# Four-deep th store ring, a longer unrolled pipeline head, and new block orders on the scalar and pool engines

A Trainium2 kernel in raw Bass, reviewed for correctness before it was run.

## The reference

~~~python
import numpy as np
import jax
import jax.numpy as jnp
def _softmax(x, axis=-1):
    return jax.nn.softmax(x, axis=axis)
def _gelu(x):
    return jax.nn.gelu(x, approximate=True)
def _silu(x):
    return jax.nn.silu(x)
def _sigmoid(x):
    return jax.nn.sigmoid(x)
def _layernorm(x, axis=-1, eps=1e-5):
    m = jnp.mean(x, axis=axis, keepdims=True)
    v = jnp.var(x, axis=axis, keepdims=True)
    return (x - m) / jnp.sqrt(v + eps)
def _scatter_add(tgt, idx, src, axis=0):
    return tgt.at[idx].add(src)
def _segment_sum(src, seg, n):
    return jax.ops.segment_sum(src, seg, n)
kernel_name = 'mk_metaformer_d1_conv_nchw128_348d61'
def setup_inputs(seed: int = 0):
    np.random.seed(seed)
    _w = jnp.asarray
    def _rec_inputs():
        import jax
        import jax.numpy as jnp
        _gk = jax.random.key(seed)
        x = -0.000125 + 0.9999 * jax.random.normal(jax.random.fold_in(_gk, 1), (16, 128, 128, 128), jnp.float32)
        return x
    x = _rec_inputs()
    def _L0_conv_setup():
        import jax, jax.numpy as jnp
        import numpy as np
        HEADS = 4
        DIM_HEAD = 32
        DIM = 128
        HIDDEN = HEADS * DIM_HEAD
        key = jax.random.key(seed)
        k1, k2, k3, k4 = jax.random.split(key, 4)
        b, c, h, w = (16, DIM, 128, 128)
        x = jax.random.normal(k1, (b, c, h, w), dtype=jnp.float32)
        w_qkv = jax.random.normal(k2, (HIDDEN * 3, DIM), dtype=jnp.float32) * (1.0 / np.sqrt(DIM))
        w_out = jax.random.normal(k3, (DIM, HIDDEN), dtype=jnp.float32) * (1.0 / np.sqrt(HIDDEN))
        b_out = jax.random.normal(k4, (DIM,), dtype=jnp.float32) * 0.01
        g = jnp.ones((DIM,), dtype=jnp.float32)
        return {'x': x, 'w_qkv': w_qkv, 'w_out': w_out, 'b_out': b_out, 'g': g}
    _L0_conv_all = _L0_conv_setup()
    _L0_conv_in = {k: v for k, v in _L0_conv_all.items() if k in ('w_qkv', 'w_out', 'b_out', 'g', )}
    del _L0_conv_all
    def _L0_ffn_setup():
        import jax, jax.numpy as jnp
        import numpy as np
        BN_EPS = 1e-05
        key = jax.random.key(seed)
        k1, k2, k3 = jax.random.split(key, 3)
        B, T, I, H = (64, 2048, 128, 128)
        x = jax.random.normal(k1, (B, T, I), dtype=jnp.float32)
        W = jax.random.normal(k2, (H, I), dtype=jnp.float32) * (1.0 / np.sqrt(I))
        V = jnp.linalg.qr(jax.random.normal(k3, (H, H), dtype=jnp.float32))[0]
        gamma = jnp.ones((H,), dtype=jnp.float32)
        beta = jnp.zeros((H,), dtype=jnp.float32)
        return {'x': x, 'W': W, 'V': V, 'gamma': gamma, 'beta': beta}
    _L0_ffn_all = _L0_ffn_setup()
    _L0_ffn_in = {k: v for k, v in _L0_ffn_all.items() if k in ('W', 'V', 'gamma', 'beta', )}
    del _L0_ffn_all
    return {
        "x": x,
        "L0_conv_w_qkv": _L0_conv_in["w_qkv"],
        "L0_conv_w_out": _L0_conv_in["w_out"],
        "L0_conv_b_out": _L0_conv_in["b_out"],
        "L0_conv_g": _L0_conv_in["g"],
        "L0_ffn_W": _L0_ffn_in["W"],
        "L0_ffn_V": _L0_ffn_in["V"],
        "L0_ffn_gamma": _L0_ffn_in["gamma"],
        "L0_ffn_beta": _L0_ffn_in["beta"],
    }
def reference(x, L0_conv_w_qkv, L0_conv_w_out, L0_conv_b_out, L0_conv_g, L0_ffn_W, L0_ffn_V, L0_ffn_gamma, L0_ffn_beta):
    import jax
    import jax.numpy as jnp
    def _L0_conv_ref(x, w_qkv, w_out, b_out, g):
        import jax, jax.numpy as jnp
        import numpy as np
        HEADS = 4
        DIM_HEAD = 32
        DIM = 128
        HIDDEN = HEADS * DIM_HEAD
        b, c, h, w = x.shape
        n = h * w
        scale = DIM_HEAD ** (-0.5)
        qkv = jnp.einsum('bcxy,oc->boxy', x, w_qkv)
        q, k, v = jnp.split(qkv, 3, axis=1)
        rs = lambda t: t.reshape(b, HEADS, DIM_HEAD, n)
        q, k, v = (rs(q), rs(k), rs(v))
        q = jax.nn.softmax(q, axis=-2) * scale
        k = jax.nn.softmax(k, axis=-1)
        v = v / n
        context = jnp.einsum('bhdn,bhen->bhde', k, v)
        out = jnp.einsum('bhde,bhdn->bhen', context, q)
        out = out.reshape(b, HIDDEN, h, w)
        out = jnp.einsum('bcxy,oc->boxy', out, w_out) + b_out[None, :, None, None]
        mean = jnp.mean(out, axis=1, keepdims=True)
        var = jnp.var(out, axis=1, keepdims=True)
        return (out - mean) * jax.lax.rsqrt(var + 1e-05) * g[None, :, None, None]
    def _L0_ffn_ref(x, W, V, gamma, beta):
        import jax, jax.numpy as jnp
        import numpy as np
        BN_EPS = 1e-05
        B, T, H = (x.shape[0], x.shape[1], W.shape[0])
        Wx = jnp.einsum('bti,hi->bth', x, W)
        flat = Wx.reshape(B * T, H)
        mean = jnp.mean(flat, axis=0)
        var = jnp.var(flat, axis=0)
        Wx = ((flat - mean) * jax.lax.rsqrt(var + BN_EPS) * gamma + beta).reshape(B, T, H)
        Vt = V.T
        def step(yt, wx_t):
            yt = jax.nn.sigmoid(wx_t + yt @ Vt)
            return (yt, yt)
        y0 = jnp.zeros((B, H), dtype=Wx.dtype)
        _, ys = jax.lax.scan(step, y0, jnp.swapaxes(Wx, 0, 1))
        return jnp.swapaxes(ys, 0, 1)
    def _gn(v, G=32, eps=1e-5):
        B_, C_, H_, W_ = v.shape
        g = v.reshape(B_, G, C_ // G, H_, W_)
        m = jnp.mean(g, axis=(2, 3, 4), keepdims=True)
        s = jnp.var(g, axis=(2, 3, 4), keepdims=True)
        return ((g - m) / jnp.sqrt(s + eps)).reshape(v.shape)
    def _ln_c(v, eps=1e-6):
        m = jnp.mean(v, axis=1, keepdims=True)
        s = jnp.var(v, axis=1, keepdims=True)
        return (v - m) / jnp.sqrt(s + eps)
    def _ln_t(v, eps=1e-5):
        m = jnp.mean(v, axis=-1, keepdims=True)
        s = jnp.var(v, axis=-1, keepdims=True)
        return (v - m) / jnp.sqrt(s + eps)
    def _to_tokens(v):
        B_, C_, H_, W_ = v.shape
        return v.reshape(B_, C_, H_ * W_).transpose(0, 2, 1)
    def _from_tokens(t, like):
        B_, C_, H_, W_ = like.shape
        return t.transpose(0, 2, 1).reshape(B_, C_, H_, W_)
    x = x + _L0_conv_ref(_ln_c(x), L0_conv_w_qkv, L0_conv_w_out, L0_conv_b_out, L0_conv_g)
    t = _to_tokens(x)
    t = t + _L0_ffn_ref(_ln_t(t), L0_ffn_W, L0_ffn_V, L0_ffn_gamma, L0_ffn_beta)
    x = _from_tokens(t, x)
    return x
_drawn_inputs = setup_inputs
def setup_inputs(seed=0):
    import zlib
    import numpy as np
    out = dict(_drawn_inputs(seed))
    spreads = {'L0_conv_g': (1.0, 0.2), 'L0_ffn_gamma': (1.0, 0.6), 'L0_ffn_beta': (0.0, 0.556)}
    factors = {'L0_conv_w_qkv': 8.0, 'L0_conv_w_out': 8.0}
    for name, (base, spread) in spreads.items():
        noise = np.random.default_rng([zlib.crc32(name.encode()), seed]).standard_normal(out[name].shape)
        drawn = base * np.exp(spread * noise) if base else spread * noise
        out[name] = jnp.asarray(drawn.astype(out[name].dtype))
    for name, factor in factors.items():
        out[name] = (out[name] * factor).astype(out[name].dtype)
    return out
~~~

## The kernel before

This version passed the check below.

Parts that the change does not touch are left out, as marked.

~~~python
import numpy as np
import concourse.bass as bass
from concourse import mybir
from contextlib import ExitStack
F32 = mybir.dt.float32
I32 = mybir.dt.int32
ALU = mybir.AluOpType
ACT = mybir.ActivationFunctionType
AX = mybir.AxisListType.X
C = 128
HEADS = 4
DH = C // HEADS
CH = 512
TL = CH // 128
SEG = 1024
SG = 4
ST = CH // SG
T = 64
TH = T // 2
GS = 4
NG = T // GS
RING = 2
CONTRACT = 1.01
HEAD = 8
def build(nc, x, w_qkv, w_out, b_out, g, W, V, gamma, beta, out):
    B, _, N = x.shape
    NC = N // CH
    J = N // SEG
    NB = SEG // T
    COLS = B * J
    CC = COLS // 2
    TOK = B * N
    assert NC >= 16 and J % SG == 0 and SEG // ST == 8 and ST == 2 * T and NC % 4 == 0 and NC > HEAD and B >= 2 and NB % 2 == 0 and CC * GS <= 512 and RING * GS <= T
    x1_s = nc.dram_tensor("x1_scratch", (NB, C, COLS, T), F32).ap()
    th_s = nc.dram_tensor("th_scratch", (2 * NB, C, COLS, TH), F32).ap()
    x_v = x.rearrange("b c (m s n) -> b c m s n", s=SG, n=SEG)
    with ExitStack() as ctx:
        def sem(name):
            return ctx.enter_context(nc.semaphore(name))
        def sb(name, shape, dt=F32, stack=ctx):
            return stack.enter_context(nc.sbuf_tensor(name, shape, dt))
        bank = [ctx.enter_context(nc.psum_tensor(f"bank{i}", [C, 512], F32)) for i in range(8)]
        ident = sb("ident", [C, C])
        VT = sb("VT", [C, C])
        WzT = sb("WzT", [C, C])
        zbias = sb("zbias", [C, 1])
        y = [sb(f"y{c}", [C, RING, GS, CC]) for c in range(2)]
        y_start = [sb(f"y_start{c}", [C, CC]) for c in range(2)]
# ... lines 49 to 53 left out
        xT_ps, x_bn, x_mv, x_var, x_rstd, x_mr, stat, ln = (
            sem(s) for s in ("xT_ps", "x_bn", "x_mv", "x_var", "x_rstd", "x_mr", "stat", "ln"))
        xh_ps, xh_sb, k_ps, kc_max, k_max, ek_sb, ekT_ps, ekT_sb, g_ps, z_upd, g_upd = (
            sem(s) for s in ("xh_ps", "xh_sb", "k_ps", "kc_max", "k_max", "ek_sb", "ekT_ps", "ekT_sb", "g_ps", "z_upd", "g_upd"))
        q_ps, q_max, q_sub, q_exp, q_tot, q_rec, q_nrm, qh_ps, qh_sb = (
            sem(s) for s in ("q_ps", "q_max", "q_sub", "q_exp", "q_tot", "q_rec", "q_nrm", "qh_ps", "qh_sb"))
        q_kept = [sem(f"q_kept{i}") for i in range(2)]
        img_init, img_rz, gs_sb, gT_ps, gT_sb, ctx_ps, ctx_sb, m_ps, m_sb = (
            sem(s) for s in ("img_init", "img_rz", "gs_sb", "gT_ps", "gT_sb", "ctx_ps", "ctx_sb", "m_ps", "m_sb"))
        x2_in = [sem(f"x2_in{i}") for i in range(4)]
        q_in = [sem(f"q_in{i}") for i in range(4)]
        o_ps, o_sq, o_var, o_rstd, o_nrm, on_ps, x1_sb, x1T_ps, s_bn, s_mv, s_var, s_rstd, thT_sb, gram_ps, th_ps, th_sb = (
            sem(s) for s in ("o_ps", "o_sq", "o_var", "o_rstd", "o_nrm", "on_ps", "x1_sb", "x1T_ps", "s_bn", "s_mv", "s_var",
                             "s_rstd", "thT_sb", "gram_ps", "th_ps", "th_sb"))
        x1_st = [sem(f"x1_st{i}") for i in range(4)]
        th_st = [sem(f"th_st{i}") for i in range(2)]
        bn_c, bn_ps, bn_var, bn_veps, bn_rstd, bn_w, bn_wps, bn_done = (
            sem(s) for s in ("bn_c", "bn_ps", "bn_var", "bn_veps", "bn_rstd", "bn_w", "bn_wps", "bn_done"))
        settled = {e.engine: sem(f"settled_{n}") for n, e in (("sp", nc.sync), ("pool", nc.gpsimd), ("dve", nc.vector))}
        th_in = [sem(f"th_in{h}") for h in range(2)]
        x1_in = [sem(f"x1_in{p}") for p in range(2)]
        out_st = [sem(f"out_st{p}") for p in range(2)]
        start_ok = [sem(f"start_ok{c}") for c in range(2)]
        z_done = sem("z_done")
        pre_ps = [sem(f"pre_ps{c}") for c in range(2)]
        y_sb = [sem(f"y_sb{c}") for c in range(2)]
        slot_free = [sem(f"slot_free{c}") for c in range(2)]
        a = ExitStack()
        def sa(name, shape, dt=F32):
            return sb(name, shape, dt, a)
        wqkv_in = sa("wqkv_in", [C, 3, C])
# ... lines 85 to 92 left out
        WT = sa("WT", [C, C])
# ... lines 94 to 112 left out
        Z = sa("Z", [C, 1])
        G = sa("G", [C, C])
        Gs = sa("Gs", [C, C])
        GT = sa("GT", [C, C])
        ctxT = sa("ctxT", [C, C])
        MT = sa("MT", [C, C])
# ... lines 119 to 123 left out
        q_inv = sa("q_inv", [C, 2, TL * HEADS])
        qhT = sa("qhT", [C, 2, CH])
        qh = sa("qh", [C, 2, CH])
        q_image = sa("q_image", [C, N])
        x2in = sa("x2in", [C, 4, CH])
        qin = sa("qin", [C, 4, CH])
        sq = sa("sq", [C, 2, CH])
        ssq = sa("ssq", [C, 2, TL])
        orstd = sa("orstd", [C, 2, TL])
        onT = sa("onT", [C, 2, CH])
        s6 = sa("s6", [C, TL, 6])
        smv = sa("smv", [C, 2, TL, 2])
        srstd = sa("srstd", [C, 2, TL])
        thT = sa("thT", [C, 2, TL, C + 1])
        x1o = sa("x1o", [C, 4, CH])
        tho = sa("tho", [C, 2, CH])
        cov = sa("cov", [C, C + 1])
        Wz = sa("Wz", [C, C])
        gram = bank[0]
        xT_b = [bank[1], bank[2]]
        xh_b, k_b, q_b, tr_b, ekT_b = bank[3], bank[4], bank[5], bank[6], bank[7]
        o_b, on_b, x1T_b, th_b = [bank[1], bank[2]], bank[3], [bank[4], bank[5]], bank[6]
        def settle(eng):
            eng.sem_inc(settled[eng.engine], 1)
        class Step:
            def __init__(self, b, s, k=None):
                self.b, self.s, self.k = b, s, k
            def has(self, lag):
                if self.k is None:
                    return 0 <= self.s - lag < NC
                assert self.s >= lag
# ... lines 155 to 159 left out
            def slot(self, lag, ring):
                return (self.s - lag) % ring
            def in_slot(self, lag, ring):
                c = (self.s - lag) // ring + 1
                return self.b * (NC // ring) + (c if self.k is None else c + self.k * (4 // ring))
# ... lines 165 to 178 left out
        SWEEP = NB * NG
        zero_col = [yb[:].rearrange("p (b j) -> p b j", j=J) for yb in y_start]
        def scan_dma(sp):
            sp.wait_ge(bn_done, 1)
            sp.dma_start(th_t[0][:], th_s[2 * NB - 2]).then_inc(th_in[0], 16)
            sp.dma_start(th_t[1][:], th_s[2 * NB - 1]).then_inc(th_in[1], 16)
            sweeps = sp.value_load(n_sweeps[0:1, 0:1], min_val=1, max_val=J)
            with sp.Fori(0, sweeps) as w:
                def load_th(blk, h):
                    sp.wait_ge(z_done, w * 2 * NB + 2 * blk + h + 1)
                    sp.dma_start(th_t[h][:], th_s[bass.ds(2 * blk + h, 1)].rearrange("o c s t -> (o c) s t")).then_inc(th_in[h], 16)
                def load_x1(blk, p):
                    sp.dma_start(x1_t[p][:], x1_s[bass.ds(blk, 1)].rearrange("o c s t -> (o c) s t")).then_inc(x1_in[p], 16)
                def store(blk, p):
                    for c in range(2):
                        sp.wait_ge(slot_free[c], w * SWEEP + blk * NG + NG + RING)
                        settle(sp)
                    src = x1_t[p][:].rearrange("c (b j) t -> c b j t", j=J)
# ... lines 197 to 217 left out
                for p in range(2):
                    sp.wait_ge(out_st[p], (stores + NB // 2) * 16 * B)
                    settle(sp)
        def scan_tensor(pe):
            def block_steps(group, halves, start):
                def z_piece(g, u, c):
                    if g * GS + u in (0, TH) and c == 0:
                        pe.wait_ge(th_in[g * GS // TH], 16 * halves)
                    tt = g * GS + u
                    i = pe.matmul(z_b[c][g % 2][:, u * CC:(u + 1) * CC], WzT[:],
# ... lines 228 to 231 left out
                for u in range(GS):
                    for c in range(2):
                        if u == 0 and start is None:
                            pe.wait_ge(y_sb[c], group * GS - GS)
                        z_piece(0, u, c)
                for g in range(NG):
                    for u in range(GS):
                        for c in range(2):
# ... lines 240 to 242 left out
                            else:
                                pe.wait_ge(y_sb[c], (group + g) * GS + u)
                                last = y[c][:, (g if u else g - 1) % RING, (u - 1) % GS, :]
                            pe.matmul(z_b[c][g % 2][:, u * CC:(u + 1) * CC], VT[:], last, start=False, stop=(u == GS - 1),
# ... lines 247 to 258 left out
        def scan_scalar(act):
            def block_steps(group, used):
                for g in range(NG):
                    for u in range(GS):
                        for c in range(2):
                            act.wait_ge(pre_ps[c], (group + g) * GS + u + 1)
                            if u == 0 and used is not None:
                                act.wait_ge(slot_free[c], used + g + 1)
# ... lines 267 to 274 left out
        def scan_vector(dve):
# ... lines 276 to 279 left out
            with dve.Fori(0, sweeps) as w:
                for c in range(2):
                    dve.wait_ge(y_sb[c], (w * SWEEP + NG) * GS)
                    ends = y[c][:, RING - 1, GS - 1, :].rearrange("p (b j) -> p b j", j=J)
                    dve.tensor_copy(zero_col[c][:, :, 1:J], ends[:, :, 0:J - 1]).then_inc(start_ok[c], 1)
                with dve.Fori(0, NB // 2) as k:
                    for p in range(2):
                        dve.wait_ge(x1_in[p], (w * (NB // 2) + k + 1) * 16)
                        for g in range(NG):
                            for c in range(2):
                                dve.wait_ge(y_sb[c], (w * SWEEP + (2 * k + p) * NG + NG + g + 1) * GS)
                                dst = x1_t[p][:, c * CC:(c + 1) * CC, g * GS:(g + 1) * GS]
                                dve.tensor_tensor(dst, dst, y[c][:, g % RING, :, :].rearrange("p u s -> p s u"),
                                                  ALU.add).then_inc(slot_free[c], 1)
        block = ctx.enter_context(nc.Block())
        @block.sync
        def _(sp):
# ... lines 297 to 307 left out
            def load_a1(b, m, i):
                sp.dma_start(xin[:, i % 4, :].rearrange("c (s n) -> c s n", n=ST), chunk(b, m, i)).then_inc(x_in[i % 4], 16)
            def load_x2(b, m, i):
                sp.dma_start(x2in[:, i % 4, :].rearrange("c (s n) -> c s n", n=ST), chunk(b, m, i)).then_inc(x2_in[i % 4], 16)
            def load_q(m, i):
                sp.dma_start(qin[:, i % 4, :], q_image[:, bass.ds((8 * m + i) * CH, CH)]).then_inc(q_in[i % 4], 16)
            def store_x1(b, m, i):
                nb = ST // T
                sp.wait_ge(x1_sb, b * NC + 8 * m + i + 1)
                sp.dma_start(x1_s[i * nb:(i + 1) * nb, :, bass.ds(b * J + SG * m, SG), :].rearrange("k c s t -> c k (s t)"),
                             x1o[:, i % 4, :].rearrange("c (k w) -> c k w", k=nb)).then_inc(x1_st[i % 4], 16)
            def store_th(b, m, i):
                nb = ST // TH
                sp.wait_ge(th_sb, b * NC + 8 * m + i + 1)
                sp.dma_start(th_s[i * nb:(i + 1) * nb, :, bass.ds(b * J + SG * m, SG), :].rearrange("k c s t -> c k (s t)"),
                             tho[:, i % 2, :].rearrange("c (k w) -> c k w", k=nb)).then_inc(th_st[i % 2], 16)
            def one_image(b, first, last):
                E = NC // 8
                L = NC // 4
                def turn1(m, i):
                    sp.wait_ge(xT_ps, b * NC + 8 * m + i + 1)
                    load_a1(b, m, i + 4)
                with sp.Fori(0, E - 1) as m:
                    for i in range(8):
                        turn1(m, i)
                for i in range(4):
                    turn1(E - 1, i)
                for i in range(4):
                    load_x2(b, 0, i)
                if not first:
                    for u in range(4):
                        sp.wait_ge(x1_st[u], b * L * 16)
                        settle(sp)
                    for u in range(2):
                        sp.wait_ge(th_st[u], b * L * 32)
                        settle(sp)
                for u in range(2):
                    sp.wait_ge(q_kept[u], (b + 1) * L * 32)
                    settle(sp)
                for i in range(4):
                    load_q(0, i)
                if not last:
                    for i in range(4):
                        load_a1(b + 1, 0, i)
                def turn2(m, i, th=True, ahead=True):
                    if ahead:
                        sp.wait_ge(o_ps, b * NC + 8 * m + i + 1)
                        load_q(m, i + 4)
                    if th:
                        store_th(b, m - (i < 4), (i - 4) % 8)
# ... lines 358 to 364 left out
                        for i in range(8):
                            turn2(m, i)
                for i in range(8):
                    turn2(E - 1, i, ahead=i < 4)
                for i in range(4, 8):
                    store_th(b, E - 1, i)
            for i in range(4):
                load_a1(0, 0, i)
            one_image(0, True, B == 1)
            if B > 2:
                with sp.Fori(1, B - 1) as b:
                    one_image(b, False, False)
            one_image(B - 1, False, True)
            for u in range(4):
                sp.wait_ge(x1_st[u], B * NC * 4)
            for u in range(2):
                sp.wait_ge(th_st[u], B * NC * 8)
            scan_dma(sp)
        @block.tensor
        def _(pe):
            pe.wait_ge(w_in, 8 * 16)
            pe.wait_ge(ident_ok, 1)
            srcs = [wqkv_in[:, 0, :], wqkv_in[:, 1, :], wqkv_in[:, 2, :], wout_in[:]]
            for i, s in enumerate(srcs):
                pe.transpose(bank[1][:, i * C:(i + 1) * C], s, ident[:]).then_inc(wT_ps, 1)
            for i, s in enumerate([W_in[:], V_in[:]]):
                pe.transpose(bank[2][:, i * C:(i + 1) * C], s, ident[:]).then_inc(wT_ps, 1)
            pe.wait_ge(wT_sb, 6)
            pe.matmul(bank[3][:, 0:C], VT[:], VT[:], start=True, stop=True).then_inc(wT_ps, 1)
            pe.wait_ge(cert, 1)
            pe.transpose(bank[3][0:1, C:2 * C], small[:, 0:1], ident[:]).then_inc(wT_ps, 1)
            pe.matmul(gram[:, 0:C + 1], zeros[:, 0:C], zeros[:], start=True, stop=False, skip_group_check=True)
            pe.wait_ge(setup, 1)
            with pe.Fori(0, B) as b:
                def step(S):
                    if S.has(0):
                        pe.wait_ge(x_in[S.slot(0, 4)], 16 * S.in_slot(0, 4))
                        if S.has(2):
                            pe.wait_ge(ln, S.upto(2))
# ... lines 404 to 406 left out
                    if S.has(2):
# ... lines 408 to 411 left out
                        if S.has(3):
                            pe.wait_ge(q_sub, S.upto(3))
                        for t in range(TL):
                            i = pe.matmul(q_b[:, t * C:(t + 1) * C], xh[:, S.slot(2, 2), t * C:(t + 1) * C], WqT[:], start=True, stop=True)
# ... lines 416 to 429 left out
                    if S.has(3):
                        pe.wait_ge(ekT_sb, S.upto(3))
                        if S.has(4):
                            pe.wait_ge(qh_sb, S.upto(4))
                        for t in range(TL):
                            i = pe.matmul(tr_b[:, 0:C], ekT[:, S.slot(3, 2), t * C:(t + 1) * C], xhT[:, S.slot(3, 4), t, :],
                                          start=(t == 0), stop=(t == TL - 1))
                        i.then_inc(g_ps, 1)
                    if S.has(2):
                        pe.wait_ge(ek_sb, S.upto(2))
                        if S.has(3):
                            pe.wait_ge(ekT_sb, S.upto(3))
                        for t in range(TL):
                            i = pe.transpose(ekT_b[:, t * C:(t + 1) * C], ek[:, S.slot(2, 2), t * C:(t + 1) * C], ident[:])
                        i.then_inc(ekT_ps, 1)
                image(pe, b, step, A1_DEPTH)
                pe.wait_ge(qh_sb, (b + 1) * NC)
                pe.wait_ge(q_sub, (b + 1) * NC)
                pe.wait_ge(ekT_sb, (b + 1) * NC)
                pe.wait_ge(gs_sb, b + 1)
                pe.transpose(tr_b[:, 0:C], Gs[:], ident[:]).then_inc(gT_ps, 1)
# ... lines 451 to 455 left out
                def step2(S):
# ... lines 457 to 463 left out
                    if S.has(0):
                        pe.wait_ge(q_in[S.slot(0, 4)], 16 * S.in_slot(0, 4))
                        for t in range(TL):
                            i = pe.matmul(o_b[S.slot(0, 2)][:, t * C:(t + 1) * C], qin[:, S.slot(0, 4), t * C:(t + 1) * C], MT[:],
                                          start=True, stop=True)
                        i.then_inc(o_ps, 1)
                    if S.has(3):
                        pe.wait_ge(x1_sb, S.upto(3))
                        if S.has(5):
                            pe.wait_ge(thT_sb, S.upto(5))
                        for t in range(TL):
                            i = pe.transpose(x1T_b[S.slot(3, 2)][:, t * C:(t + 1) * C], x1o[:, S.slot(3, 4), t * C:(t + 1) * C], ident[:])
                        i.then_inc(x1T_ps, 1)
                    if S.has(5):
                        pe.wait_ge(thT_sb, S.upto(5))
                        for t in range(TL):
                            i = pe.matmul(gram[:, 0:C + 1], thT[:, S.slot(5, 2), t, 0:C], thT[:, S.slot(5, 2), t, :], start=False, stop=False,
# ... lines 481 to 487 left out
                image(pe, b, step2, A2_DEPTH)
                pe.wait_ge(th_sb, (b + 1) * NC)
            pe.wait_ge(bn_c, 1)
            pe.matmul(bank[1][:, 0:C + 1], WT[:], cov[:], start=True, stop=True).then_inc(bn_ps, 1)
            pe.wait_ge(bn_w, 1)
            pe.transpose(bank[2][:, 0:C], Wz[:], ident[:]).then_inc(bn_wps, 1)
            pe.wait_ge(bn_done, 1)
            scan_tensor(pe)
        @block.scalar
        def _(act):
            act.wait_ge(wT_ps, 6)
            for i, d in enumerate([WqT[:], WkT[:], WvT[:], WoT[:]]):
                act.copy(d, bank[1][:, i * C:(i + 1) * C]).then_inc(wT_sb, 1)
            for i, d in enumerate([WT[:], VT[:]]):
                act.copy(d, bank[2][:, i * C:(i + 1) * C]).then_inc(wT_sb, 1)
            with act.Fori(0, B) as b:
                def step(S):
                    if S.has(3):
                        act.wait_ge(q_sub, S.upto(3))
                        act.activation(qs[:, S.slot(3, 4), :], qs[:, S.slot(3, 4), :], ACT.Exp).then_inc(q_exp, 1)
                    if S.has(3):
                        act.wait_ge(ekT_ps, S.upto(3))
                        if S.has(5):
                            act.wait_ge(g_ps, S.upto(5))
                        act.copy(ekT[:, S.slot(3, 2), :], ekT_b[:]).then_inc(ekT_sb, 1)
                    if S.has(1):
                        act.wait_ge(stat, S.upto(1))
                        if S.has(5):
                            act.wait_ge(g_ps, S.upto(5))
                        p = S.slot(1, 2)
                        for t in range(TL):
                            i = act.activation(xhT[:, S.slot(1, 4), t, :], xT_b[p][:, t * C:(t + 1) * C], ACT.Identity,
                                               bias=nmr[:, p, t:t + 1], scale=rstd[:, p, t:t + 1])
                        i.then_inc(ln, 1)
                    if S.has(4):
                        act.wait_ge(qh_ps, S.upto(4))
                        if S.has(6):
                            act.wait_ge(q_kept[S.slot(6, 2)], 16 * S.in_slot(6, 2))
                        act.copy(qh[:, S.slot(4, 2), :], tr_b[:]).then_inc(qh_sb, 1)
                    if S.has(2):
                        act.wait_ge(k_max, S.upto(2))
                        if S.has(6):
                            act.wait_ge(g_upd, S.upto(6))
                        a4, p = S.slot(2, 4), S.slot(2, 2)
                        act.activation(alpha[:, a4:a4 + 1], nmax[:, 1 - p:2 - p], ACT.Exp, bias=nmax[:, p:p + 1], scale=-1.0)
                        if S.has(4):
                            act.wait_ge(ekT_ps, S.upto(4))
                        act.activation(ek[:, p, :], k_b[:], ACT.Exp, bias=nmax[:, p:p + 1],
                                       accum_out=zc[:, a4:a4 + 1]).then_inc(ek_sb, 1)
                    if S.has(1):
                        act.wait_ge(xh_ps, S.upto(1))
                        if S.has(3):
                            act.wait_ge(q_ps, S.upto(3))
                        act.copy(xh[:, S.slot(1, 2), :], xh_b[:]).then_inc(xh_sb, 1)
                    if S.has(4):
                        act.wait_ge(qh_sb, S.upto(4))
                        act.dma_start(q_image[:, bass.ds(S.local(4) * CH, CH)], qh[:, S.slot(4, 2), :]).then_inc(q_kept[S.slot(4, 2)], 16)
                image(act, b, step, A1_DEPTH)
                act.wait_ge(gT_ps, b + 1)
                act.copy(GT[:], tr_b[:, 0:C]).then_inc(gT_sb, 1)
                def step2(S):
                    if S.has(6):
                        act.wait_ge(th_ps, S.upto(6))
                        if S.has(8):
                            act.wait_ge(th_st[S.slot(8, 2)], 16 * S.in_slot(8, 2))
                        act.copy(tho[:, S.slot(6, 2), :].rearrange("c (k h s t) -> c k h s t", h=2, s=SG, t=TH),
                                 th_b[:].rearrange("c (k s h t) -> c k h s t", h=2, s=SG, t=TH)).then_inc(th_sb, 1)
                    if S.has(1):
                        act.wait_ge(o_rstd, S.upto(1))
                        if S.has(3):
                            act.wait_ge(on_ps, S.upto(3))
                        p = S.slot(1, 2)
                        for t in range(TL):
                            i = act.activation(onT[:, p, t * C:(t + 1) * C], o_b[p][:, t * C:(t + 1) * C], ACT.Copy,
                                               scale=orstd[:, p, t:t + 1])
                        i.then_inc(o_nrm, 1)
                    if S.has(0):
                        act.wait_ge(o_ps, S.upto(0))
                        if S.has(2):
                            act.wait_ge(o_var, S.upto(2))
                        p = S.slot(0, 2)
# ... lines 569 to 574 left out
        def _(pool):
# ... lines 576 to 580 left out
            with pool.Fori(0, B) as b:
                def step(S):
                    if S.has(0):
                        p = S.slot(0, 2)
                        pool.wait_ge(x_mv, S.upto(0))
                        settle(pool)
                        pool.tensor_scalar(veps[:, 0, :], mv[:, p, :, 1], 1e-6, None, ALU.add).then_inc(x_var, 1)
                        if S.has(2):
                            pool.wait_ge(ln, S.upto(2))
                        pool.wait_ge(x_var, S.upto(0))
                        pool.tensor_tensor(rstd[:, p, :], veps[:, 0, :], minus_half[:], ALU.pow).then_inc(x_rstd, 1)
                        pool.wait_ge(x_rstd, S.upto(0))
                        pool.tensor_tensor(mr[:], mv[:, p, :, 0], rstd[:, p, :], ALU.mult).then_inc(x_mr, 1)
                        pool.wait_ge(x_mr, S.upto(0))
                        settle(pool)
                        pool.tensor_scalar(nmr[:, p, :], mr[:], -1.0, None, ALU.mult).then_inc(stat, 1)
                    if S.has(3):
                        pool.wait_ge(q_rec, S.upto(3))
                        if S.has(5):
                            pool.wait_ge(qh_ps, S.upto(5))
                        pool.tensor_tensor(qhT[:, S.slot(3, 2), :].rearrange("q (h d) -> q h d", d=DH),
                                           qs[:, S.slot(3, 4), :].rearrange("q (h d) -> q h d", d=DH),
                                           q_inv[:, S.slot(3, 2), :].unsqueeze(2).to_broadcast([C, TL * HEADS, DH]),
                                           ALU.mult).then_inc(q_nrm, 1)
                image(pool, b, step, A1_DEPTH)
                def step2(S):
                    if S.has(0):
                        p = S.slot(0, 2)
                        pool.wait_ge(o_sq, S.upto(0))
                        if S.has(1):
                            pool.wait_ge(o_rstd, S.upto(1))
                        settle(pool)
                        pool.tensor_scalar(veps[:, 1, :], ssq[:, p, :], 1.0 / C, 1e-5, ALU.mult, ALU.add).then_inc(o_var, 1)
                        if S.has(2):
                            pool.wait_ge(o_nrm, S.upto(2))
                        pool.wait_ge(o_var, S.upto(0))
                        pool.tensor_tensor(orstd[:, p, :], veps[:, 1, :], minus_half[:], ALU.pow).then_inc(o_rstd, 1)
                    if S.has(4):
                        p = S.slot(4, 2)
                        pool.wait_ge(s_mv, S.upto(4))
                        if S.has(5):
                            pool.wait_ge(s_rstd, S.upto(5))
                        settle(pool)
                        pool.tensor_scalar(veps[:, 2, :], smv[:, p, :, 1], 1e-5, None, ALU.add).then_inc(s_var, 1)
                        if S.has(6):
                            pool.wait_ge(thT_sb, S.upto(6))
                        pool.wait_ge(s_var, S.upto(4))
                        pool.tensor_tensor(srstd[:, p, :], veps[:, 2, :], minus_half[:], ALU.pow).then_inc(s_rstd, 1)
                image(pool, b, step2, A2_DEPTH)
            pool.wait_ge(bn_var, 1)
            pool.tensor_scalar(small[:, 13:14], small[:, 9:10], 1e-5, None, ALU.add).then_inc(bn_veps, 1)
            pool.wait_ge(bn_veps, 1)
            pool.tensor_tensor(small[:, 10:11], small[:, 13:14], minus_half[:, 0:1], ALU.pow).then_inc(bn_rstd, 1)
        @block.vector
        def _(dve):
            step_n = [0]
            def chain(ins):
                step_n[0] += 1
                ins.then_inc(dve_chain, 1)
                dve.wait_ge(dve_chain, step_n[0])
            chain(dve.memset(head_mask[:], 0.0))
            for h in range(HEADS):
                dve.memset(head_mask[h * DH:(h + 1) * DH, h * DH:(h + 1) * DH], 1.0)
# ... lines 644 to 653 left out
            dve.wait_ge(wT_ps, 7)
            dve.tensor_reduce(small[:, 0:1], bank[3][:, 0:C], AX, ALU.add, apply_absolute_value=True).then_inc(cert, 1)
            dve.wait_ge(wT_ps, 8)
            chain(dve.tensor_reduce(cert_row[:, 0:1], bank[3][0:1, C:2 * C], AX, ALU.max))
            chain(dve.tensor_scalar(cert_row[:, 1:2], cert_row[:, 0:1], CONTRACT, None, ALU.is_le))
            dve.tensor_scalar(n_sweeps[:], cert_row[:, 1:2], float(1 - J), float(J), ALU.mult, ALU.add).then_inc(setup, 1)
            with dve.Fori(0, B) as b:
                dve.memset(nmax[:, 1:2], 3e38).then_inc(img_init, 1)
                dve.memset(Z[:], 0.0).then_inc(img_init, 1)
                dve.memset(G[:], 0.0).then_inc(img_init, 1)
                def step(S):
# ... lines 665 to 679 left out
                    if S.has(2):
# ... lines 681 to 692 left out
                        if S.has(3):
                            dve.wait_ge(q_sub, S.upto(3))
                        qv = q_b[:].rearrange("q (h d) -> q h d", d=DH)
                        dve.tensor_reduce(q_mx[:], qv, AX, ALU.max).then_inc(q_max, 1)
                    if S.has(3):
                        a4 = S.slot(3, 4)
                        dve.wait_ge(q_exp, S.upto(3))
                        if S.has(4):
                            dve.wait_ge(q_rec, S.upto(4))
                        dve.tensor_reduce(q_sum[:], qs[:, a4, :].rearrange("q (h d) -> q h d", d=DH), AX, ALU.add).then_inc(q_tot, 1)
                        dve.wait_ge(ek_sb, S.upto(3))
                        if S.has(4):
                            dve.wait_ge(z_upd, S.upto(4))
                        dve.scalar_tensor_tensor(Z[:], Z[:], alpha[:, a4:a4 + 1], zc[:, a4:a4 + 1],
                                                 ALU.mult, ALU.add).then_inc(z_upd, 1)
                        dve.wait_ge(q_tot, S.upto(3))
                        if S.has(5):
                            dve.wait_ge(q_nrm, S.upto(5))
                        dve.reciprocal(q_inv[:, S.slot(3, 2), :], q_sum[:]).then_inc(q_rec, 1)
                        dve.wait_ge(g_ps, S.upto(3))
                        if S.has(4):
                            dve.wait_ge(g_upd, S.upto(4))
                        dve.scalar_tensor_tensor(G[:], G[:], alpha[:, a4:a4 + 1], tr_b[:, 0:C],
                                                 ALU.mult, ALU.add).then_inc(g_upd, 1)
                    if S.has(2):
                        dve.wait_ge(q_max, S.upto(2))
                        if S.has(6):
                            dve.wait_ge(q_nrm, S.upto(6))
                        dve.tensor_tensor(qs[:, S.slot(2, 4), :].rearrange("q (h d) -> q h d", d=DH), qv,
                                          q_mx[:].unsqueeze(2).to_broadcast([C, TL * HEADS, DH]), ALU.subtract).then_inc(q_sub, 1)
                image(dve, b, step, A1_DEPTH)
                dve.wait_ge(z_upd, (b + 1) * NC)
                dve.reciprocal(small[:, 5:6], Z[:]).then_inc(img_rz, 1)
                dve.wait_ge(img_rz, b + 1)
                dve.wait_ge(g_upd, (b + 1) * NC)
                dve.tensor_scalar(Gs[:], G[:], small[:, 5:6], DH ** -0.5 / N, ALU.mult, ALU.mult).then_inc(gs_sb, 1)
                dve.wait_ge(ctx_ps, b + 1)
                dve.tensor_tensor(ctxT[:], tr_b[:, C:2 * C], head_mask[:], ALU.mult).then_inc(ctx_sb, 1)
                dve.wait_ge(m_ps, b + 1)
                dve.tensor_tensor(MT[:], tr_b[:, 0:C], bias_rows[:], ALU.add).then_inc(m_sb, 1)
                def step2(S):
                    if S.has(5):
                        p = S.slot(5, 2)
                        dve.wait_ge(s_rstd, S.upto(5))
                        if S.has(7):
                            dve.wait_ge(th_ps, S.upto(7))
                        for t in range(TL):
                            i = dve.tensor_scalar(thT[:, p, t, 0:C], x1T_b[p][:, t * C:(t + 1) * C], smv[:, p, t, 0:1],
                                                  srstd[:, p, t:t + 1], ALU.subtract, ALU.mult)
                        i.then_inc(thT_sb, 1)
                    if S.has(2):
                        u = S.slot(2, 4)
                        dve.wait_ge(on_ps, S.upto(2))
                        dve.wait_ge(x2_in[u], 16 * S.in_slot(2, 4))
                        if S.has(6):
                            dve.wait_ge(x1T_ps, S.upto(6))
                            dve.wait_ge(x1_st[u], 16 * S.in_slot(6, 4))
                        x1_v = x1o[:, u, :].rearrange("c (k s t) -> c k s t", s=SG, t=T)
                        on_v, x2_v = (a.rearrange("c (s k t) -> c k s t", s=SG, t=T) for a in (on_b[:], x2in[:, u, :]))
# ... lines 752 to 755 left out
                    if S.has(3):
                        p = S.slot(3, 2)
                        dve.wait_ge(x1T_ps, S.upto(3))
                        if S.has(4):
                            dve.wait_ge(s_mv, S.upto(4))
                        for t in range(TL):
                            i = dve.bn_stats(s6[:, t, :], x1T_b[p][:, t * C:(t + 1) * C])
                        i.then_inc(s_bn, 1)
                        if S.has(5):
                            dve.wait_ge(thT_sb, S.upto(5))
                        dve.wait_ge(s_bn, S.upto(3))
                        settle(dve)
                        for t in range(TL):
                            i = dve.bn_aggr(smv[:, p, t, :], s6[:, t, :])
                        i.then_inc(s_mv, 1)
                image(dve, b, step2, A2_DEPTH)
            dve.wait_ge(gram_ps, B * NC)
# ... lines 773 to 787 left out
_INS = ["x", "L0_conv_w_qkv", "L0_conv_w_out", "L0_conv_g", "L0_conv_b_out", "L0_ffn_W", "L0_ffn_V", "L0_ffn_gamma", "L0_ffn_beta"]
def program(nc, shapes):
    t = {n: nc.dram_tensor(f"in_{n}", s, F32, kind="ExternalInput").ap() for n, s in shapes.items()}
    out = nc.dram_tensor("out", shapes["x"], F32, kind="ExternalOutput").ap()
# ... lines 792 to 803 left out
~~~

## The change

The th staging buffer `tho` and its store semaphores `th_st` grow from two slots to four, so the scalar engine's copy of a chunk waits for the store four chunks back instead of two. The longer reach (lag 10) needs a longer statically unrolled head, so `HEAD` goes from 8 to 12 and the assertion follows. In the first sweep the scalar engine normalises the newest chunk before it does the older chunks' exp and transpose copy. In the second sweep the pool engine computes the token rstd of the older chunk before the output rstd of the newest one.

~~~diff
--- before.py
+++ after.py
@@ -20,18 +20,18 @@
 GS = 4
 NG = T // GS
 RING = 2
 CONTRACT = 1.01
-HEAD = 8
+HEAD = 12
 def build(nc, x, w_qkv, w_out, b_out, g, W, V, gamma, beta, out):
     B, _, N = x.shape
     NC = N // CH
     J = N // SEG
     NB = SEG // T
     COLS = B * J
     CC = COLS // 2
     TOK = B * N
-    assert NC >= 16 and J % SG == 0 and SEG // ST == 8 and ST == 2 * T and NC % 4 == 0 and NC > HEAD and B >= 2 and NB % 2 == 0 and CC * GS <= 512 and RING * GS <= T
+    assert NC > HEAD and J % SG == 0 and SEG // ST == 8 and ST == 2 * T and NC % 4 == 0 and B >= 2 and NB % 2 == 0 and CC * GS <= 512 and RING * GS <= T
     x1_s = nc.dram_tensor("x1_scratch", (NB, C, COLS, T), F32).ap()
     th_s = nc.dram_tensor("th_scratch", (2 * NB, C, COLS, TH), F32).ap()
     x_v = x.rearrange("b c (m s n) -> b c m s n", s=SG, n=SEG)
     with ExitStack() as ctx:
@@ -65,9 +65,9 @@
         o_ps, o_sq, o_var, o_rstd, o_nrm, on_ps, x1_sb, x1T_ps, s_bn, s_mv, s_var, s_rstd, thT_sb, gram_ps, th_ps, th_sb = (
             sem(s) for s in ("o_ps", "o_sq", "o_var", "o_rstd", "o_nrm", "on_ps", "x1_sb", "x1T_ps", "s_bn", "s_mv", "s_var",
                              "s_rstd", "thT_sb", "gram_ps", "th_ps", "th_sb"))
         x1_st = [sem(f"x1_st{i}") for i in range(4)]
-        th_st = [sem(f"th_st{i}") for i in range(2)]
+        th_st = [sem(f"th_st{i}") for i in range(4)]
         bn_c, bn_ps, bn_var, bn_veps, bn_rstd, bn_w, bn_wps, bn_done = (
             sem(s) for s in ("bn_c", "bn_ps", "bn_var", "bn_veps", "bn_rstd", "bn_w", "bn_wps", "bn_done"))
         settled = {e.engine: sem(f"settled_{n}") for n, e in (("sp", nc.sync), ("pool", nc.gpsimd), ("dve", nc.vector))}
         th_in = [sem(f"th_in{h}") for h in range(2)]
@@ -135,9 +135,9 @@
         smv = sa("smv", [C, 2, TL, 2])
         srstd = sa("srstd", [C, 2, TL])
         thT = sa("thT", [C, 2, TL, C + 1])
         x1o = sa("x1o", [C, 4, CH])
-        tho = sa("tho", [C, 2, CH])
+        tho = sa("tho", [C, 4, CH])
         cov = sa("cov", [C, C + 1])
         Wz = sa("Wz", [C, C])
         gram = bank[0]
         xT_b = [bank[1], bank[2]]
@@ -319,9 +319,9 @@
             def store_th(b, m, i):
                 nb = ST // TH
                 sp.wait_ge(th_sb, b * NC + 8 * m + i + 1)
                 sp.dma_start(th_s[i * nb:(i + 1) * nb, :, bass.ds(b * J + SG * m, SG), :].rearrange("k c s t -> c k (s t)"),
-                             tho[:, i % 2, :].rearrange("c (k w) -> c k w", k=nb)).then_inc(th_st[i % 2], 16)
+                             tho[:, i % 4, :].rearrange("c (k w) -> c k w", k=nb)).then_inc(th_st[i % 4], 16)
             def one_image(b, first, last):
                 E = NC // 8
                 L = NC // 4
                 def turn1(m, i):
@@ -336,11 +336,9 @@
                     load_x2(b, 0, i)
                 if not first:
                     for u in range(4):
                         sp.wait_ge(x1_st[u], b * L * 16)
-                        settle(sp)
-                    for u in range(2):
-                        sp.wait_ge(th_st[u], b * L * 32)
+                        sp.wait_ge(th_st[u], b * L * 16)
                         settle(sp)
                 for u in range(2):
                     sp.wait_ge(q_kept[u], (b + 1) * L * 32)
                     settle(sp)
@@ -376,10 +374,9 @@
                     one_image(b, False, False)
             one_image(B - 1, False, True)
             for u in range(4):
                 sp.wait_ge(x1_st[u], B * NC * 4)
-            for u in range(2):
-                sp.wait_ge(th_st[u], B * NC * 8)
+                sp.wait_ge(th_st[u], B * NC * 4)
             scan_dma(sp)
         @block.tensor
         def _(pe):
             pe.wait_ge(w_in, 8 * 16)
@@ -501,25 +498,25 @@
             for i, d in enumerate([WT[:], VT[:]]):
                 act.copy(d, bank[2][:, i * C:(i + 1) * C]).then_inc(wT_sb, 1)
             with act.Fori(0, B) as b:
                 def step(S):
+                    if S.has(1):
+                        act.wait_ge(stat, S.upto(1))
+                        if S.has(5):
+                            act.wait_ge(g_ps, S.upto(5))
+                        p = S.slot(1, 2)
+                        for t in range(TL):
+                            i = act.activation(xhT[:, S.slot(1, 4), t, :], xT_b[p][:, t * C:(t + 1) * C], ACT.Identity,
+                                               bias=nmr[:, p, t:t + 1], scale=rstd[:, p, t:t + 1])
+                        i.then_inc(ln, 1)
                     if S.has(3):
                         act.wait_ge(q_sub, S.upto(3))
                         act.activation(qs[:, S.slot(3, 4), :], qs[:, S.slot(3, 4), :], ACT.Exp).then_inc(q_exp, 1)
                     if S.has(3):
                         act.wait_ge(ekT_ps, S.upto(3))
                         if S.has(5):
                             act.wait_ge(g_ps, S.upto(5))
                         act.copy(ekT[:, S.slot(3, 2), :], ekT_b[:]).then_inc(ekT_sb, 1)
-                    if S.has(1):
-                        act.wait_ge(stat, S.upto(1))
-                        if S.has(5):
-                            act.wait_ge(g_ps, S.upto(5))
-                        p = S.slot(1, 2)
-                        for t in range(TL):
-                            i = act.activation(xhT[:, S.slot(1, 4), t, :], xT_b[p][:, t * C:(t + 1) * C], ACT.Identity,
-                                               bias=nmr[:, p, t:t + 1], scale=rstd[:, p, t:t + 1])
-                        i.then_inc(ln, 1)
                     if S.has(4):
                         act.wait_ge(qh_ps, S.upto(4))
                         if S.has(6):
                             act.wait_ge(q_kept[S.slot(6, 2)], 16 * S.in_slot(6, 2))
@@ -547,11 +544,11 @@
                 act.copy(GT[:], tr_b[:, 0:C]).then_inc(gT_sb, 1)
                 def step2(S):
                     if S.has(6):
                         act.wait_ge(th_ps, S.upto(6))
-                        if S.has(8):
-                            act.wait_ge(th_st[S.slot(8, 2)], 16 * S.in_slot(8, 2))
-                        act.copy(tho[:, S.slot(6, 2), :].rearrange("c (k h s t) -> c k h s t", h=2, s=SG, t=TH),
+                        if S.has(10):
+                            act.wait_ge(th_st[S.slot(10, 4)], 16 * S.in_slot(10, 4))
+                        act.copy(tho[:, S.slot(6, 4), :].rearrange("c (k h s t) -> c k h s t", h=2, s=SG, t=TH),
                                  th_b[:].rearrange("c (k s h t) -> c k h s t", h=2, s=SG, t=TH)).then_inc(th_sb, 1)
                     if S.has(1):
                         act.wait_ge(o_rstd, S.upto(1))
                         if S.has(3):
@@ -603,8 +600,19 @@
                                            q_inv[:, S.slot(3, 2), :].unsqueeze(2).to_broadcast([C, TL * HEADS, DH]),
                                            ALU.mult).then_inc(q_nrm, 1)
                 image(pool, b, step, A1_DEPTH)
                 def step2(S):
+                    if S.has(4):
+                        p = S.slot(4, 2)
+                        pool.wait_ge(s_mv, S.upto(4))
+                        if S.has(5):
+                            pool.wait_ge(s_rstd, S.upto(5))
+                        settle(pool)
+                        pool.tensor_scalar(veps[:, 2, :], smv[:, p, :, 1], 1e-5, None, ALU.add).then_inc(s_var, 1)
+                        if S.has(6):
+                            pool.wait_ge(thT_sb, S.upto(6))
+                        pool.wait_ge(s_var, S.upto(4))
+                        pool.tensor_tensor(srstd[:, p, :], veps[:, 2, :], minus_half[:], ALU.pow).then_inc(s_rstd, 1)
                     if S.has(0):
                         p = S.slot(0, 2)
                         pool.wait_ge(o_sq, S.upto(0))
                         if S.has(1):
@@ -614,19 +622,8 @@
                         if S.has(2):
                             pool.wait_ge(o_nrm, S.upto(2))
                         pool.wait_ge(o_var, S.upto(0))
                         pool.tensor_tensor(orstd[:, p, :], veps[:, 1, :], minus_half[:], ALU.pow).then_inc(o_rstd, 1)
-                    if S.has(4):
-                        p = S.slot(4, 2)
-                        pool.wait_ge(s_mv, S.upto(4))
-                        if S.has(5):
-                            pool.wait_ge(s_rstd, S.upto(5))
-                        settle(pool)
-                        pool.tensor_scalar(veps[:, 2, :], smv[:, p, :, 1], 1e-5, None, ALU.add).then_inc(s_var, 1)
-                        if S.has(6):
-                            pool.wait_ge(thT_sb, S.upto(6))
-                        pool.wait_ge(s_var, S.upto(4))
-                        pool.tensor_tensor(srstd[:, p, :], veps[:, 2, :], minus_half[:], ALU.pow).then_inc(s_rstd, 1)
                 image(pool, b, step2, A2_DEPTH)
             pool.wait_ge(bn_var, 1)
             pool.tensor_scalar(small[:, 13:14], small[:, 9:10], 1e-5, None, ALU.add).then_inc(bn_veps, 1)
             pool.wait_ge(bn_veps, 1)
~~~

## The check

The check is the build for the chip, then a run in the instruction-level simulator with its race detector on. The run must end, and the outputs must be finite and agree with the reference within bounds. The ways it can end:

A. it passes
B. a data race: two accesses to the same memory (SBUF, PSUM or DRAM) that nothing orders, a PSUM bank conflict among them
C. a semaphore race: a wait that different increments can meet, or an increment or clear that is not ordered with a wait and can change what the wait sees
D. deadlock or hang: instructions wait on each other for ever, whether the build finds the cycle, the simulator stops, or the run times out
E. NaN or inf turns up in an output or on the way
F. wrong values: finite, but they differ from the reference by more than the check allows
G. a read of memory that was never written or still holds another tile's data, or an access out of bounds
H. the build refuses the kernel: no space, an operand or instruction that the hardware rules do not allow, or a check of the builder such as low-precision accumulation
I. the chip stops the program with an error

## The review, before the run

Sizes: N=16384, CH=512, so NC=32, J=16, COLS=256, CC=128, B=16.

**th ring, steady state.** At step s the scalar engine writes `tho[:, S.slot(6, 4), :]` (chunk s-6). First it waits `th_st[S.slot(10, 4)]` for chunk s-10, which has the same slot mod 4.
- Static step s=10 waits for 16*(8b+1), the first store of slot 0 in that image.
- In the loop s=12+u. With u=0 the chunk is 2+4k, slot 2, count 1+k. With u=2 it is 4+4k, slot 0, count 2+k. Both are right.
- The last tail copy, s=37, waits for chunk 27: slot 3, count 7. Right.
- SP stores from `tho[:, i % 4, :]` and increments `th_st[i % 4]`. `store_th` gets (i-4)%8, which is congruent to the chunk mod 4.
- The next store on a slot follows `th_sb`, which follows the scalar engine's wait. Only one store per semaphore is in flight, so no other increment can meet a wait.

**th ring, image seam.** Steps 6 to 9 now carry no `th_st` wait, where before it was steps 6 and 7. SP covers them: `sp.wait_ge(th_st[u], b * L * 16)` for all four u comes before `load_q(0, i)`. The order then runs through q_in, o_ps, the normalise and x1 chain, and th_ps. Eight stores per slot per image give 128 = L*16. The final wait B*NC*4 = 128B also matches.

**HEAD.** In the loop form `has` asserts `self.s >= lag`; lag 10 needs HEAD >= 10. HEAD=12 keeps slots aligned mod 4, leaving (32-12)/4 = 5 trips if the unshown `image` covers the rest in fours. NC > 12 holds.

**Scalar order, first sweep.** At step s the normalise of chunk s-1 needs `stat` from pool step s-1 and `g_ps` of chunk s-5 from PE step s-2. Those in turn need scalar work only up to step s-1: ek of s-4, ekT of s-5, q_exp of s-5. No wait leads back to the exp or ekT copy of chunk s-3 in the same step, so there is no cycle.

`ln` no longer implies that step's ekT copy and exp. The visible consumers wait explicitly: PE on `ekT_sb` upto(3) before both the G matmul and the rewrite of `ekT_b`, DVE on `q_exp` upto(3), and the pool engine's read of `qs` on `q_rec` upto(3). The xhT slot is still guarded by `g_ps` upto(5). xT_b, nmr and rstd are still guarded by `ln` upto(2).

**Pool order, second sweep.** The rstd of chunk s-4 needs `s_mv` from DVE step s-1. That needs x1T from PE step s-1, which waits for `o_nrm` of chunk s-3; the scalar engine raises it after `o_rstd` of that chunk, from pool step s-3. `thT_sb` of chunk s-6 comes from DVE step s-1, whose `s_rstd` came from pool step s-2. None of this needs `o_rstd` of chunk s.

SP turn t waits for `th_sb` of chunk t-4, scalar step t+2. Through `o_rstd` of chunk t this reaches DVE step t-1, whose loads and stores come from earlier SP turns. No cycle. The blocks use separate rows of `veps` (1 and 2), and both keep their self-waits and `settle`.

**Space.** `tho` adds 4 KiB per partition. The first-phase buffers come to about 175 KiB, with `q_image` taking 64. Two more semaphores bring the total to 109, under the 256 on the core, of which some are reserved. The scan loads are issued after `bn_done` and all store waits.

**Numerics.** No arithmetic, layout or dtype changes; `tho` slots are written whole before each store.

**Least trust.** SP's seam used to `settle` after every wait; now an x1_st wait and a th_st wait share one. PE and DVE already issue several loop-valued waits in a row without it, for example on_ps, x2_in, x1T_ps, x1_st, so this should hold. The body of `image` is also not shown.

A 89%, B 3%, C 2%, D 2%, E 0.5%, F 1%, G 0.5%, H 1.5%, I 0.5%.

Forecast: A.

## The result

The version passed the check.

## Which parts matter

Each of these was run through the same check:

- the change without its part at lines 380 to 512 (from `for u in range(2):`) of the kernel before: failed with a data race ("RaceCondition: Single-core race (core 0) / READ(qs) without proper synchronization with prior op WRITE(qs) which is Activation instruction #19, but this READ is only synchronized with Activation instructions through #17. / Prior Instruction I-6058 : ACT Activation wait:S[q_sub]>=R[Activation_tmp_6036] out=[dt.float32@qs_set:[[2048, 128], [1, 512]]] in=[dt.float32@qs_set:[[2048, 128], [1, 512]], 0, 1, 0] func=ActivationFunctionType.Exp  update:S[q_exp]++1")
- the change without its part at lines 522 to 553 (from `if S.has(4):`) of the kernel before: deadlocked ("DeadlockException: Deadlock detected! / simulate(): machine quiescent with 31 timeline(s) still parked — deadlock: /   core 0 I-2235: parked on DeviceAcquire { device: Engine { engine: PE, component: WAIT_STAGE }, role: OTHER, parts: DeviceParts { mask: 65535, mode: 0 } }")
- the change without its part at lines 607 to 628 (from `if S.has(0):`) of the kernel before: passed the check

## Why

**The th ring.** The scalar engine writes `tho[:, S.slot(6, 4), :]` after `act.wait_ge(th_st[S.slot(10, 4)], 16 * S.in_slot(10, 4))`. Chunks s-6 and s-10 share a slot modulo 4.
- With NC=32, step 10 of image b waits for 16*(8b+1), the first store of slot 0 in that image.
- Step 37 waits for chunk 27, the seventh store of slot 3.
- SP uses the same ring on the other side: `tho[:, i % 4, :]` and `.then_inc(th_st[i % 4], 16)`.

**The image seam.** Steps 6 to 9 of each image carry no `th_st` wait. From the second image on they are covered by SP's loop over four semaphores, `sp.wait_ge(th_st[u], b * L * 16)`, which precedes `load_q(0, i)`. L=8, so each slot gains 8*16=128 per image, and the value is met exactly. The final `B * NC * 4` is 2048 for B=16, again exact. Keeping `b * L * 32` on four semaphores would ask for twice what arrives. Looping over two only would leave slots 2 and 3 with no `th_st` wait at the seam. Neither slip was run.

**The head.** `has` contains `assert self.s >= lag` for looped steps, so lag 10 does not fit a head of 8. `HEAD = 12` does. That part was not run alone, and the body of `image` is not printed.

**The scalar reorder.** The runs with parts left out concern mainly this. The change can be read as taking lines 505 to 512 (the exp and the ekT copy) away and putting them back before line 522. The first run then keeps the old blocks and also has the new ones, so exp runs twice in place on `qs`.

Counting activations from one:
- six weight copies;
- five in step 1;
- seven in step 2, where the `ek` exp is #17 and the `xh` copy #18;
- the first exp of step 3 is #19.

That matches the message. The unsynchronised READ fits the second exp of step 3. It waits on `q_sub` again, which says nothing about #19. The scalar engine has learned of its own work only up to #17, through `ek_sb` to PE and back by `ekT_ps`. So program order on one engine did not count as order between the write and the read.

The second run takes the blocks away and does not put them back. Nothing then increments `ekT_sb` or `q_exp`. In PE's step 3, `pe.wait_ge(ekT_sb, S.upto(3))` stands before the G matmul, and no scalar instruction can satisfy it. The message shows PE parked in its wait stage, which fits, though it names no semaphore.

In the full change each block stands once. The printed consumers wait on the block's own semaphore, DVE on `q_exp` and PE on `ekT_sb`, or on one that follows it, as the pool engine's read of `qs` does with `q_rec`. None of these relies on `ln` coming later, so moving the normalise earlier removes no order they need. Its own waits, `stat` and `g_ps` of chunk s-5, need scalar work of earlier steps only, as far as the printed code shows.

**The pool reorder.** Without it the kernel also passes, so both orders pass the check. Each block keeps its own waits and its own row of `veps` (1 and 2).

**Not settled.** Both failing runs also left out th-ring edits: the first the final SP wait, the second the scalar side of `tho`. They stop on the doubled or missing blocks, so they do not test the ring arithmetic. The ring rests on the counts above and on the full version's pass.

## On a chip

The pass gives no chip timing for the deeper ring or the new orders; nothing shown measures them. The Trainium skill's "ScalarE: Activation LUTs" reports measured `Exp` errors of up to 165 ULP on trn2, and nothing shown says whether the simulator reproduces them.

## The review in hindsight

The forecast was right. The deciding step for the ring was counting stores against waits in numbers: "Eight stores per slot per image give 128 = L*16", together with noticing that "Steps 6 to 9 now carry no `th_st` wait" and finding the SP wait that covers them.

For the scalar engine the deciding step was "`ln` no longer implies that step's ekT copy and exp", followed by checking that PE waits on `ekT_sb` and DVE on `q_exp`. The pool order was argued free of cycles, and the full change passed with it; the run without that part passed with the old order.

The place given the least trust, the single `settle` after two waits at the seam, raised no complaint. The failing runs do not bear on it, since they stop on the doubled or missing scalar blocks.

## What to carry to other kernels

When a ring is deepened, recount every place that knows its depth: writer slot, reader slot, the lag and count of the wait, the seam between outer trips, and the final drain. When a block is moved within an engine's program, check that it stands exactly once and that each consumer waits on the block's own semaphore or on one that follows it, not on a neighbour that used to come later. Two in-place operations on one engine with no semaphore between them can be a race even in program order, as the run with the doubled exp suggests.
